# A change to a kernel

A Trainium2 kernel in Tile for eight cores. Each change is traced through the code before it is run; then its result is given, and at the end why.

## The inputs

From the reference program:

~~~python
kernel_name = 'mk_seq_preln_d2_jaxref_r8_ab8d63'
~~~

The reference program's inputs, by name, type and shape, before any split over the cores:

~~~text
L0_attn_x: bfloat16 [1, 1024, 256]
L0_attn_Wq: bfloat16 [256, 256]
L0_attn_Wk: bfloat16 [256, 256]
L0_attn_Wv: bfloat16 [256, 256]
L0_attn_Wo: bfloat16 [256, 256]
L0_ffn_w_gate_up: bfloat16 [2048, 256]
L0_ffn_w_down: bfloat16 [256, 1024]
L1_attn_wq: bfloat16 [256, 2048]
L1_attn_wk: bfloat16 [256, 512]
L1_attn_wv: bfloat16 [256, 512]
L1_attn_wo: bfloat16 [2048, 256]
L1_ffn_w_fc: bfloat16 [1024, 256]
L1_ffn_w_proj: bfloat16 [256, 1024]
~~~

## The kernel

This version passes the check below.

~~~python
import numpy as np
import ml_dtypes
from concourse import mybir
import concourse.bass as bass
ACT = mybir.ActivationFunctionType
ALU = mybir.AluOpType
AX = mybir.AxisListType
BF = mybir.dt.bfloat16
F32 = mybir.dt.float32
G = [list(range(8))]
ALL = ("core_a", "core_b", "hbm")
def input_shard_spec():
    return {
        "L0_attn_x": (None, ALL, None),
        "L0_ffn_w_gate_up": (ALL, None),
        "L0_ffn_w_down": (None, ALL),
        "L1_attn_wq": (None, ALL),
        "L1_attn_wk": (None, ALL),
        "L1_attn_wv": (None, ALL),
        "L1_ffn_w_fc": (ALL, None),
        "L1_ffn_w_proj": (None, ALL),
    }
def _bf(a):
    return np.ascontiguousarray(np.asarray(a, np.float32).astype(ml_dtypes.bfloat16))
def _tables():
    t = np.arange(1024, dtype=np.float32)
    fr = (np.float32(10000.0) ** (-np.arange(0, 64, 2, dtype=np.float32) / np.float32(64))).astype(np.float32)
    th = np.outer(fr, t).astype(np.float32)
    cos, sin = np.cos(th), np.sin(th)
    cosT = np.concatenate([cos] * 4, 0)
    sinT = np.concatenate([-sin, sin, -sin, sin], 0)
    return cosT, sinT
def kernel(tc, ins, outs):
    nc = tc.nc
    out = outs[0]
    V, S, P, T, SP = nc.vector, nc.scalar, nc.gpsimd, nc.tensor, nc.sync
    E = mybir.EngineType
    cos_np, sin_np = _tables()
    tabs_d = nc.inline_tensor(_bf(np.stack([cos_np, sin_np], 1)), name="ropetab")
    consts_np = np.zeros((128, 384), np.float32)
    consts_np[:, 0:128] = np.eye(128)
    neg = np.where(np.triu(np.ones((128, 128))) > 0, 0.0, -1e30)
    consts_np[:, 128:256] = neg
    consts_np[:, 256:384] = neg
    consts_d = nc.inline_tensor(_bf(consts_np), name="constsb")
    with tc.sbuf_pool(name="w", bufs=1) as wp, tc.sbuf_pool(name="rot", bufs=3) as rp, \
         tc.psum_pool(name="psS", bufs=2) as pS, tc.psum_pool(name="psB", bufs=2) as pB, \
         tc.psum_pool(name="psO", bufs=2) as pO, \
         tc.manual_schedule(engines={E.PE, E.Activation, E.DVE, E.Pool, E.SP}):
        def psS():
            return pS.tile([128, 1024], F32, name="s", tag="s")
        def psB(cols=512, dt=F32):
            return pB.tile([128, cols], dt, name="b", tag="b")
        def psO(cols=512, dt=F32):
            return pO.tile([128, cols], dt, name="o", tag="o")
        def sb(shape, nm, dt=BF):
            return wp.tile(shape, dt, name=nm)
        xs = sb([128, 256], "xs")
        cst = sb([128, 384], "cst")
        wgu, wdn = sb([128, 2, 256], "wgu"), sb([128, 2, 128], "wdn")
        wfc, wpj = sb([128, 256], "wfc"), sb([128, 2, 128], "wpj")
        wq0, wk0, wv0, wo0 = (sb([128, 2, 256], n) for n in ("wq0", "wk0", "wv0", "wo0"))
        wq1, wk1, wv1 = sb([128, 2, 256], "wq1"), sb([128, 2, 64], "wk1"), sb([128, 2, 64], "wv1")
        tabs, wo1 = sb([128, 2, 1024], "tabs"), sb([128, 16, 256], "wo1")
        r2 = lambda n: ins[n].rearrange("(t p) f -> p t f", p=128)
        ident, neg2 = cst[:, 0:128], cst[:, 128:384]
        SP.dma_start(out=xs[:], in_=ins["L0_attn_x"][0])
        SP.dma_start(out=cst[:], in_=consts_d[:, :])
        SP.dma_start(out=wgu[:], in_=r2("L0_ffn_w_gate_up"))
        SP.dma_start(out=wdn[:], in_=r2("L0_ffn_w_down"))
        SP.dma_start(out=wfc[:], in_=ins["L1_ffn_w_fc"][:, :])
        SP.dma_start(out=wpj[:], in_=r2("L1_ffn_w_proj"))
        SP.dma_start(out=wk0[:], in_=r2("L0_attn_Wk"))
        SP.dma_start(out=wq0[:], in_=r2("L0_attn_Wq"))
        S.preload_act_table_set("natural_log_exp_and_others")
        e5, e6 = sb([128, 1], "e5", F32), sb([128, 1], "e6", F32)
        onesf = sb([128, 128], "onesf", F32)
        clc = sb([128, 2], "clc", F32)
        CL = float((128.0 - 1e-6) / 128.0)
        junk = sb([128, 512], "junk")
        vS = sb([128, 8, 65], "vS")
        V.memset(junk[:], 0.25)
        V.memset(e5[:], 1e-5)
        V.memset(e6[:], 1e-6)
        V.memset(onesf[:], 1.0)
        V.memset(clc[:, 0:1], CL)
        V.memset(clc[:, 1:2], -CL)
        def warm(n, mk=psO):
            d = mk()
            for _ in range(n):
                T.matmul(d[:, 0:512], lhsT=junk[:, 0:128], rhs=junk[:], start=True, stop=True)
        def stats(src, nm):
            st = sb([128, 6], "st" + nm, F32)
            mv = sb([128, 2], "mv" + nm, F32)
            V.bn_stats(st[:], src)
            V.bn_aggr(mv[:], st[:])
            return mv
        def rstd(var, eps, nm):
            rs = sb([128, 1], "rs" + nm, F32)
            S.activation(rs[:], var, ACT.Ln, bias=eps[:])
            S.activation(rs[:], rs[:], ACT.Exp, scale=-0.5)
            return rs
        def norm(src, nm, eps):
            mv = stats(src, nm)
            rs = rstd(mv[:, 1:2], eps, nm)
            y = sb([128, 256], "y" + nm)
            V.tensor_scalar(y[:], src, mv[:, 0:1], rs[:], ALU.subtract, ALU.mult)
            return y
        def transp2(src, mk):
            pt = mk(256, BF)
            for i in range(2):
                T.transpose(pt[:, i * 128:(i + 1) * 128], src[:, i * 128:(i + 1) * 128], ident)
            return pt
        two = lambda ap: ap.rearrange("p (n f) -> p n f", n=2)
        warm(7)
        xn = norm(xs[:], "1", e5)
        xall = sb([128, 8, 256], "xall")
        w0m, w0a = sb([128, 772], "w0m"), sb([128, 8, 772], "w0a")
        gs = sb([128, 2], "gs", F32)
        pw = psB(768, BF)
        for o in range(2):
            for k in range(2):
                T.transpose(pw[:, k * 256 + o * 128:k * 256 + o * 128 + 128], wgu[:, o, k * 128:(k + 1) * 128], ident)
        for k in range(2):
            T.transpose(pw[:, 512 + k * 128:640 + k * 128], wdn[:, k, :], ident)
        S.copy(w0m[:, 0:768], pw[:])
        V.tensor_reduce(gs[:, 0:1], wfc[:], axis=AX.X, op=ALU.add, apply_absolute_value=True)
        V.tensor_reduce(gs[:, 1:2], wpj[:], axis=AX.XY, op=ALU.add, apply_absolute_value=True)
        V.tensor_copy(w0m[:, 768:770], gs[:])
        V.tensor_tensor(w0m[:, 770:772], gs[:], w0m[:, 768:770], ALU.subtract)
        with tc.collective(replica_groups=G, shared_outs=[xall[:], w0a[:]], sems=2) as cc:
            ra, rb = cc.sems
            i1 = cc.remote_dma_broadcast_einops(xall[:], xn[:], remote_sem=ra, repeat="R p f -> S p R f")
            i2 = cc.remote_dma_broadcast_einops(w0a[:], w0m[:], remote_sem=rb, repeat="R p f -> S p R f")
            cc.wait_inc(ra, i1, acquire=[xall[:]])
            cc.wait_inc(rb, i2, acquire=[w0a[:]])
        P.memset(vS[:], 1.0)
        V.memset(wv0[:, 0, 0:1], 0.0)
        SP.dma_start(out=wv0[:], in_=r2("L0_attn_Wv"))
        SP.dma_start(out=wo0[:], in_=r2("L0_attn_Wo"))
        pt = transp2(xn[:], psO)
        xnT = sb([128, 2, 128], "xnT")
        S.copy(xnT[:], two(pt[:]))
        pw2 = psB(512, BF)
        for k in range(2):
            T.transpose(pw2[:, k * 128:(k + 1) * 128], wfc[:, k * 128:(k + 1) * 128], ident)
            T.transpose(pw2[:, 256 + k * 128:384 + k * 128], wpj[:, k, :], ident)
        wT1 = sb([128, 512], "wT1")
        S.copy(wT1[:], pw2[:])
        warm(6)
        Gh, Gl, Th, Tl = (sb([128, 2, 256], n) for n in ("Gh", "Gl", "Th", "Tl"))
        for m in range(2):
            g_ = psB(256)
            for r in range(8):
                T.matmul(g_[:], lhsT=xall[:, r, m * 128:(m + 1) * 128], rhs=xall[:, r, :], start=r == 0, stop=r == 7)
            S.copy(Gh[:, m, :], g_[:])
            V.tensor_tensor(Gl[:, m, :], g_[:], Gh[:, m, :], ALU.subtract)
        sc0 = float(1.0 / np.sqrt(8.0))
        warm(1)
        ts = [psO(256), psO(256)]
        n = 0
        for src in (Gh, Gl):
            for k in range(2):
                for m in range(2):
                    T.matmul(ts[m][:], lhsT=src[:, k, m * 128:(m + 1) * 128], rhs=wk0[:, k, :], start=n == 0, stop=n == 3)
                n += 1
        for m in range(2):
            S.activation(Th[:, m, :], ts[m][:], ACT.Copy, scale=-sc0)
            V.scalar_tensor_tensor(Tl[:, m, :], ts[m][:], -sc0, Th[:, m, :], ALU.mult, ALU.subtract)
        warm(2)
        ss = [psB(256), psB(256)]
        n = 0
        for src in (Th, Tl):
            for k in range(2):
                for m in range(2):
                    T.matmul(ss[m][:], lhsT=wq0[:, k, m * 128:(m + 1) * 128], rhs=src[:, k, :], start=n == 0, stop=n == 3)
                n += 1
        pv = psO(256)
        for f in range(2):
            for k in range(2):
                T.matmul(pv[:, f * 128:(f + 1) * 128], lhsT=wv0[:, k, f * 128:(f + 1) * 128], rhs=xnT[:, k, :], start=k == 0, stop=k == 1)
        vT = sb([128, 2, 128], "vT")
        A, wos, B = (sb([128, 2, 256], n) for n in ("A", "wos", "B"))
        mn, sm, rsm = (sb([128, 2], n, F32) for n in ("mn", "sm", "rsm"))
        for m in range(2):
            V.tensor_reduce(mn[:, m:m + 1], ss[m][:], axis=AX.X, op=ALU.min)
        for m in range(2):
            S.activation(A[:, m, :], ss[m][:], ACT.Exp, bias=mn[:, m:m + 1], scale=-1.0, accum_out=sm[:, m:m + 1])
        S.copy(vT[:], two(pv[:]))
        for m in range(2):
            V.reciprocal(rsm[:, m:m + 1], sm[:, m:m + 1])
            V.tensor_scalar(wos[:, m, :], wo0[:, m, :], rsm[:, m:m + 1], None, ALU.mult)
        warm(4)
        bs = [psB(256), psB(256)]
        for k in range(2):
            for m in range(2):
                T.matmul(bs[m][:], lhsT=A[:, k, m * 128:(m + 1) * 128], rhs=wos[:, k, :], start=k == 0, stop=k == 1)
        S.copy(B[:, 0, :], bs[0][:])
        V.tensor_copy(B[:, 1, :], bs[1][:])
        warm(1)
        p_ = psO(256)
        for k in range(2):
            T.matmul(p_[:], lhsT=vT[:, k, :], rhs=B[:, k, :], start=k == 0, stop=k == 1)
        x1 = sb([128, 256], "x1", F32)
        V.tensor_tensor(x1[:], p_[:], xs[:], ALU.add)
        SP.dma_start(out=wq1[:], in_=r2("L1_attn_wq"))
        SP.dma_start(out=wk1[:], in_=r2("L1_attn_wk"))
        SP.dma_start(out=wv1[:], in_=r2("L1_attn_wv"))
        SP.dma_start(out=tabs[:], in_=tabs_d[:, :, :])
        SP.dma_start(out=wo1[:], in_=r2("L1_attn_wo"))
        gsum, gam, thr, nthr = (sb([128, 2], n, F32) for n in ("gsum", "gam", "thr", "nthr"))
        x1n = norm(x1[:], "2", e5)
        S.preload_act_table_set("silu_and_others")
        warm(8)
        pt = transp2(x1n[:], psO)
        x1T = sb([128, 2, 128], "x1T")
        warm(1)
        V.tensor_copy(x1T[:], two(pt[:]))
        V.tensor_reduce(gsum[:], w0a[:, :, 768:772].rearrange("p r (h t) -> p t r h", h=2), axis=AX.XY, op=ALU.add)
        pgt, pup = psS(), psS()
        def gu(dst, t, j):
            for k in range(2):
                T.matmul(dst[:, j * 128:(j + 1) * 128], lhsT=w0a[:, t // 2, k * 256 + (t % 2) * 128:k * 256 + (t % 2) * 128 + 128],
                         rhs=x1T[:, k, :], start=k == 0, stop=k == 1)
        sg, h0 = sb([128, 1024], "sg"), sb([128, 1024], "h0")
        for hf in range(4):
            for j in range(2 * hf, 2 * hf + 2):
                gu(pgt, j, j)
            for j in range(2 * hf, 2 * hf + 2):
                gu(pup, 8 + j, j)
            sl = slice(hf * 256, hf * 256 + 256)
            S.activation(sg[:, sl], pgt[:, sl], ACT.Silu)
            V.tensor_tensor(h0[:, sl], pup[:, sl], sg[:, sl], ALU.mult)
        S.preload_act_table_set("natural_log_exp_and_others")
        pg = psB(2)
        T.matmul(pg[:], lhsT=onesf[:], rhs=gsum[:], start=True, stop=True)
        warm(1)
        p_ = psO(256)
        for i in range(8):
            T.matmul(p_[:], lhsT=h0[:, i * 128:(i + 1) * 128], rhs=w0a[:, i, 512:768], start=i == 0, stop=i == 7)
        V.tensor_scalar(gam[:], pg[:], 1.0 / (1024 * 256), None, ALU.mult)
        V.tensor_scalar(thr[:], gam[:], 1e-6, 0.5, ALU.add, ALU.mult)
        V.tensor_scalar(nthr[:], thr[:], -1.0, None, ALU.mult)
        x2 = sb([128, 256], "x2", F32)
        V.tensor_tensor(x2[:], p_[:], x1[:], ALU.add)
        x2n = norm(x2[:], "3", e5)
        warm(8)
        pt = transp2(x2n[:], psO)
        x2T = sb([128, 2, 128], "x2T")
        V.tensor_copy(x2T[:], two(pt[:]))
        warm(9)
        w1m, lt = sb([128, 512], "w1m"), sb([128, 512], "lt")
        for i in range(2):
            sl = slice(i * 256, i * 256 + 256)
            V.tensor_scalar(lt[:, sl], wT1[:, sl], nthr[:, i:i + 1], None, ALU.is_lt)
            V.scalar_tensor_tensor(w1m[:, sl], wT1[:, sl], thr[:, i:i + 1], lt[:, sl], ALU.is_gt, ALU.subtract)
        wqs = sb([128, 2, 4, 2, 32], "wqs")
        wqv = wq1[:].rearrange("p k (h a j) -> p k h a j", h=4, a=2)
        wkd = sb([128, 2, 2, 2, 64], "wkd")
        for k in range(2):
            for a in range(2):
                P.tensor_copy(wqs[:, k, :, a, :], wqv[:, k, :, 1 - a, :])
        for k in range(2):
            P.tensor_copy(wkd[:, k, 0], wk1[:, k, :].unsqueeze(1).to_broadcast([128, 2, 64]))
            for a in range(2):
                P.tensor_copy(wkd[:, k, 1, :, a * 32:a * 32 + 32], wk1[:, k, (1 - a) * 32:(1 - a) * 32 + 32].unsqueeze(1).to_broadcast([128, 2, 32]))
        xT, w1a = sb([128, 8, 2, 128], "xT"), sb([128, 8, 512], "w1a")
        with tc.collective(replica_groups=G, shared_outs=[xT[:], w1a[:]], sems=2) as cc:
            ra, rb = cc.sems
            i1 = cc.remote_dma_broadcast_einops(xT[:], x2T[:], remote_sem=ra, repeat="R p k f -> S p R k f")
            i2 = cc.remote_dma_broadcast_einops(w1a[:], w1m[:], remote_sem=rb, repeat="R p f -> S p R f")
            cc.wait_inc(ra, i1, acquire=[xT[:]])
            cc.wait_inc(rb, i2, acquire=[w1a[:]])
        qT = sb([128, 8, 2, 128], "qT")
        kT = sb([128, 1024], "kT")
        aT = sb([128, 8, 2, 128], "aT")
        wq_f = [wq1[:].rearrange("p k (m f) -> p k m f", m=2), wqs[:].rearrange("p k (m h) a j -> p k m (h a j)", m=2)]
        def projk(c):
            k_ = psB()
            for v in range(2):
                for k in range(2):
                    T.matmul(k_[:, v * 256:(v + 1) * 256], lhsT=wkd[:, k, v].rearrange("p r f -> p (r f)"), rhs=xT[:, 2 * c:2 * c + 2, k, :], start=k == 0, stop=k == 1)
            t3 = rp.tile([128, 2, 256], BF, name="t3", tag="t3")
            V.tensor_tensor(t3[:], two(k_[:]), tabs[:, :, c * 256:(c + 1) * 256], ALU.mult)
            V.tensor_tensor(kT[:, c * 256:(c + 1) * 256], t3[:, 0, :], t3[:, 1, :], ALU.add)
        tq = {}
        def projq(c, v, adder):
            q_ = psB()
            for m in range(2):
                for k in range(2):
                    T.matmul(q_[:, m * 256:(m + 1) * 256], lhsT=wq_f[v][:, k, m, :], rhs=xT[:, 2 * c:2 * c + 2, k, :], start=k == 0, stop=k == 1)
            t = rp.tile([128, 2, 256], BF, name=f"t{v}", tag=f"t{v}")
            cs = tabs[:, v, c * 256:(c + 1) * 256]
            V.tensor_tensor(t[:], two(q_[:]), cs.unsqueeze(1).to_broadcast([128, 2, 256]), ALU.mult)
            tq[v] = t[:].rearrange("p m (r f) -> p r m f", r=2)
            if v == 1:
                for r in range(2):
                    adder.tensor_tensor(qT[:, 2 * c + r], tq[0][:, r], tq[1][:, r], ALU.add)
        def vproj():
            v_ = psB()
            for r in range(8):
                for k in range(2):
                    T.matmul(v_[:, r * 64:(r + 1) * 64], lhsT=xT[:, r, k, :], rhs=wv1[:, k, :], start=k == 0, stop=k == 1)
            V.tensor_copy(vS[:, :, 0:64], v_[:].rearrange("p (r f) -> p r f", r=8))
        sc1 = 0.125
        blocks = [(j, kt) for j in range(8) for kt in range(j + 1)]
        pairs = [blocks[i:i + 2] for i in range(0, 36, 2)]
        o_t = {}
        def scores(p):
            sp = psS()
            s5 = sp[:].rearrange("p (g t c) -> p g t c", g=2, t=2)
            for t, (j, kt) in enumerate(pairs[p]):
                for g in range(2):
                    T.matmul(s5[:, g, t], lhsT=kT[64 * g:64 * g + 64, kt * 128:(kt + 1) * 128],
                             rhs=qT[64 * g:64 * g + 64, j].rearrange("p m f -> p (m f)"), start=True, stop=j != kt)
                if j == kt:
                    for g in range(2):
                        T.matmul(s5[:, g, t], lhsT=ident, rhs=neg2, start=False, stop=True)
            pt = rp.tile([128, 2, 2, 2, 128], BF, name="pt", tag="pt")
            S.activation(pt[:].rearrange("p g t m f -> p (g t m f)"), sp[:], ACT.Exp, scale=sc1)
            return pt
        pend = []
        def flush():
            while pend:
                j, an = pend.pop(0)
                tp = psB(256, BF)
                for m in range(2):
                    T.transpose(tp[:, m * 128:(m + 1) * 128], an[:, 128 * m:128 * m + 128], ident)
                V.tensor_copy(aT[:, j], two(tp[:]))
        def pvmm(p, pt):
            done = []
            for t, (j, kt) in enumerate(pairs[p]):
                if kt == 0:
                    o_t[j] = psO(260)
                o3 = o_t[j][:].rearrange("p (h f) -> p h f", h=4)
                for g in range(2):
                    for m in range(2):
                        T.matmul(o3[:, 2 * m + g, :], lhsT=pt[:, g, t, m, :], rhs=vS[:, kt, :], start=kt == 0 and g == 0 and m == 0, stop=kt == j,
                                 skip_group_check=True)
                if kt == j:
                    done.append(j)
            flush()
            for j in done:
                o3 = o_t[j][:].rearrange("p (h f) -> p h f", h=4)
                rec = rp.tile([128, 4], F32, name="rec", tag="rec")
                V.reciprocal(rec[:], o3[:, :, 64])
                an = rp.tile([128, 256], BF, name="an", tag="an")
                V.tensor_tensor(an[:].rearrange("p (h f) -> p h f", h=4), o3[:, :, 0:64], rec[:].unsqueeze(2).to_broadcast([128, 4, 64]), ALU.mult)
                pend.append((j, an))
        def chunk(c, adder):
            return [lambda: projk(c), lambda: projq(c, 0, adder), lambda: projq(c, 1, adder)]
        side = {1: chunk(2, P)[0:1], 2: chunk(2, P)[1:2], 3: chunk(2, P)[2:3],
                5: chunk(3, P)[0:1], 6: chunk(3, P)[1:2], 7: chunk(3, P)[2:3]}
        for f in chunk(0, V):
            f()
        pts = {0: scores(0)}
        for f in chunk(1, V):
            f()
        vproj()
        for p in range(18):
            if p + 1 < 18:
                pts[p + 1] = scores(p + 1)
            for f in side.get(p, []):
                f()
            pvmm(p, pts.pop(p))
        flush()
        warm(8)
        oT = sb([128, 8, 256], "oT")
        with tc.collective(replica_groups=G, shared_outs=[oT[:]], sems=1) as cc:
            (recv,) = cc.sems
            inc = cc.remote_dma_broadcast_einops(oT[:], aT[:].rearrange("p s m f -> p s (m f)"), remote_sem=recv, rearrange="R p S f -> S p R f")
            cc.wait_inc(recv, inc, acquire=[oT[:]])
        p_ = psB(256)
        for t in range(16):
            T.matmul(p_[:], lhsT=oT[:, t // 2, (t % 2) * 128:(t % 2) * 128 + 128], rhs=wo1[:, t, :], start=t == 0, stop=t == 15)
        x3 = sb([128, 256], "x3", F32)
        V.tensor_tensor(x3[:], p_[:], x2[:], ALU.add)
        mv4 = stats(x3[:], "4")
        rs4 = rstd(mv4[:, 1:2], e6, "4")
        S.preload_act_table_set("gelu_and_others")
        y4, z4 = sb([128, 256], "y4"), sb([128, 256], "z4")
        g4, cp4, sl4 = sb([128, 1], "g4", F32), sb([128, 2], "cp4", F32), sb([128, 1], "sl4", F32)
        V.tensor_scalar(y4[:], x3[:], mv4[:, 0:1], None, ALU.subtract)
        V.tensor_reduce(g4[:], y4[:], axis=AX.X, op=ALU.max, apply_absolute_value=True)
        V.tensor_scalar(cp4[:], clc[:], g4[:], None, ALU.mult)
        V.tensor_scalar(z4[:], y4[:], cp4[:, 0:1], cp4[:, 1:2], ALU.min, ALU.max)
        V.tensor_tensor(sl4[:], rs4[:], gam[:, 0:1], ALU.mult)
        warm(4)
        pt = transp2(z4[:], psO)
        z4T = sb([128, 2, 128], "z4T")
        V.tensor_copy(z4T[:], two(pt[:]))
        ph = psS()
        for n in range(2):
            for k in range(2):
                T.matmul(ph[:, n * 512:(n + 1) * 512], lhsT=z4T[:, k, :], rhs=w1a[:, 4 * n:4 * n + 4, k * 128:(k + 1) * 128], start=k == 0, stop=k == 1)
        hg = sb([128, 1024], "hg")
        y5, z5, sc5 = sb([128, 1024], "y5"), sb([128, 1024], "z5"), sb([128, 512], "sc5")
        mm = sb([128, 4], "mm", F32)
        st5, mv5 = sb([128, 2, 6], "st5", F32), sb([128, 2], "mv5", F32)
        for n in range(2):
            sl = slice(n * 512, n * 512 + 512)
            S.activation(hg[:, sl], ph[:, sl], ACT.Gelu, scale=sl4[:])
        S.preload_act_table_set("natural_log_exp_and_others")
        for n in range(2):
            sl = slice(n * 512, n * 512 + 512)
            V.bn_stats(st5[:, n, :], hg[:, sl])
        V.bn_aggr(mv5[:], st5[:].rearrange("p a b -> p (a b)"))
        rs5 = rstd(mv5[:, 1:2], e6, "5")
        g5, cp5, sl5 = sb([128, 2], "g5", F32), sb([128, 2], "cp5", F32), sb([128, 1], "sl5", F32)
        V.tensor_scalar(y5[:], hg[:], mv5[:, 0:1], -3e38, ALU.subtract, ALU.max, accum_out=g5[:, 0:1])
        V.tensor_scalar(z5[:], y5[:], -1.0, -3e38, ALU.mult, ALU.max, accum_out=g5[:, 1:2])
        V.tensor_tensor(g5[:, 0:1], g5[:, 0:1], g5[:, 1:2], ALU.max)
        V.tensor_scalar(cp5[:], clc[:], g5[:, 0:1], None, ALU.mult)
        z5T = sb([128, 8, 128], "z5T")
        for h in range(2):
            sl = slice(h * 512, h * 512 + 512)
            V.tensor_scalar(z5[:, sl], y5[:, sl], cp5[:, 0:1], cp5[:, 1:2], ALU.min, ALU.max)
        V.tensor_tensor(sl5[:], rs5[:], gam[:, 1:2], ALU.mult)
        warm(8)
        for h in range(2):
            pt_ = psB(512, BF)
            for i in range(4):
                T.transpose(pt_[:, i * 128:(i + 1) * 128], z5[:, (4 * h + i) * 128:(4 * h + i + 1) * 128], ident)
            (V.tensor_copy if h == 0 else S.copy)(z5T[:, 4 * h:4 * h + 4, :], pt_[:].rearrange("p (n f) -> p n f", n=4))
        p_ = psO(256)
        for i in range(8):
            T.matmul(p_[:], lhsT=z5T[:, i, :], rhs=w1a[:, i, 256:512], start=i == 0, stop=i == 7)
        ob = sb([128, 256], "ob")
        V.scalar_tensor_tensor(ob[:], p_[:], sl5[:], x3[:], ALU.mult, ALU.add)
        oa = sb([128, 8, 256], "oa")
        with tc.collective(replica_groups=G, shared_outs=[oa[:]], sems=1) as cc:
            (recv,) = cc.sems
            inc = cc.remote_dma_broadcast_einops(oa[:], ob[:], remote_sem=recv, repeat="R p f -> S p R f")
            cc.wait_inc(recv, inc, acquire=[oa[:]])
        SP.dma_start(out=out[0].rearrange("(r p) f -> p r f", r=8), in_=oa[:])
~~~

## The check

Each version is built for the chip and then run in the instruction-level simulator with its race detector on. The run must end, and the outputs must be finite and agree with the reference within bounds. A version can fail by a data race, a semaphore race, a deadlock, NaN or inf, wrong values, a read of memory that it has not written, or a refusal by the build. The simulator fills memory that was never written with NaN and refuses most reads of bytes that still belong to an earlier tile. Tile gives a tile its slot at its first write; tiles of one tag take their slots in the order in which the code first writes them, while other ready work may be reordered; a deadlock over slots is found when the kernel is built. The race detector takes semaphore waits and drains, with what follows from them, as order. Queue order serves between TensorE's matmuls and transposes, except in the row-tile case below; on another engine it does not order a compute instruction's write after an earlier compute instruction's read, whatever the distance. It also counts as data races, when nothing orders them, two engines on one PSUM bank and 32-partition quadrant, reads included; two matmuls from different row tiles of one tiling mode into one bank and quadrant; and two Pool instructions in which different Q7 cores both read or both write the same 16 partitions, the cores being counted from each operand's start partition. A wait on an engine's compute instruction covers its earlier compute instructions. Most reads of SBUF or PSUM bytes last written under another tensor's name are refused, padding included.

## Change 1, to the kernel above

~~~diff
--- before.py
+++ after.py
@@ -1,3 +1,4 @@
+from contextlib import ExitStack
 import numpy as np
 import ml_dtypes
 from concourse import mybir
@@ -46,7 +47,7 @@
     with tc.sbuf_pool(name="w", bufs=1) as wp, tc.sbuf_pool(name="rot", bufs=3) as rp, \
          tc.psum_pool(name="psS", bufs=2) as pS, tc.psum_pool(name="psB", bufs=2) as pB, \
          tc.psum_pool(name="psO", bufs=2) as pO, \
-         tc.manual_schedule(engines={E.PE, E.Activation, E.DVE, E.Pool, E.SP}):
+         tc.manual_schedule(engines={E.PE, E.Activation, E.DVE, E.Pool, E.SP}), ExitStack() as stack:
         def psS():
             return pS.tile([128, 1024], F32, name="s", tag="s")
         def psB(cols=512, dt=F32):
@@ -64,6 +65,9 @@
         tabs, wo1 = sb([128, 2, 1024], "tabs"), sb([128, 16, 256], "wo1")
         r2 = lambda n: ins[n].rearrange("(t p) f -> p t f", p=128)
         ident, neg2 = cst[:, 0:128], cst[:, 128:384]
+        xall, w0a = sb([128, 8, 256], "xall"), sb([128, 8, 772], "w0a")
+        xT, w1a = sb([128, 8, 2, 128], "xT"), sb([128, 8, 512], "w1a")
+        oT, oa = sb([128, 8, 256], "oT"), sb([128, 8, 256], "oa")
         SP.dma_start(out=xs[:], in_=ins["L0_attn_x"][0])
         SP.dma_start(out=cst[:], in_=consts_d[:, :])
         SP.dma_start(out=wgu[:], in_=r2("L0_ffn_w_gate_up"))
@@ -85,7 +89,7 @@
         V.memset(onesf[:], 1.0)
         V.memset(clc[:, 0:1], CL)
         V.memset(clc[:, 1:2], -CL)
-        def warm(n, mk=psO):
+        def warm(n, mk=psS):
             d = mk()
             for _ in range(n):
                 T.matmul(d[:, 0:512], lhsT=junk[:, 0:128], rhs=junk[:], start=True, stop=True)
@@ -100,12 +104,12 @@
             S.activation(rs[:], var, ACT.Ln, bias=eps[:])
             S.activation(rs[:], rs[:], ACT.Exp, scale=-0.5)
             return rs
-        def norm(src, nm, eps):
+        def norm(src, nm, eps, want=False):
             mv = stats(src, nm)
             rs = rstd(mv[:, 1:2], eps, nm)
             y = sb([128, 256], "y" + nm)
             V.tensor_scalar(y[:], src, mv[:, 0:1], rs[:], ALU.subtract, ALU.mult)
-            return y
+            return (y, mv) if want else y
         def transp2(src, mk):
             pt = mk(256, BF)
             for i in range(2):
@@ -114,8 +118,7 @@
         two = lambda ap: ap.rearrange("p (n f) -> p n f", n=2)
         warm(7)
         xn = norm(xs[:], "1", e5)
-        xall = sb([128, 8, 256], "xall")
-        w0m, w0a = sb([128, 772], "w0m"), sb([128, 8, 772], "w0a")
+        w0m = sb([128, 772], "w0m")
         gs = sb([128, 2], "gs", F32)
         pw = psB(768, BF)
         for o in range(2):
@@ -128,13 +131,17 @@
         V.tensor_reduce(gs[:, 1:2], wpj[:], axis=AX.XY, op=ALU.add, apply_absolute_value=True)
         V.tensor_copy(w0m[:, 768:770], gs[:])
         V.tensor_tensor(w0m[:, 770:772], gs[:], w0m[:, 768:770], ALU.subtract)
-        with tc.collective(replica_groups=G, shared_outs=[xall[:], w0a[:]], sems=2) as cc:
-            ra, rb = cc.sems
-            i1 = cc.remote_dma_broadcast_einops(xall[:], xn[:], remote_sem=ra, repeat="R p f -> S p R f")
-            i2 = cc.remote_dma_broadcast_einops(w0a[:], w0m[:], remote_sem=rb, repeat="R p f -> S p R f")
-            cc.wait_inc(ra, i1, acquire=[xall[:]])
-            cc.wait_inc(rb, i2, acquire=[w0a[:]])
+        cc = stack.enter_context(tc.collective(replica_groups=G, shared_outs=[xall[:], w0a[:], xT[:], w1a[:], oT[:], oa[:]], sems=6))
+        sx, sw0, sxT, sw1, soT, soa = cc.sems
+        def send(dst, src, sem, repeat):
+            return cc.remote_dma_broadcast_einops(dst, src, remote_sem=sem, repeat=repeat)
+        n1 = send(xall[:], xn[:], sx, "R p f -> S p R f")
+        n2 = send(w0a[:], w0m[:], sw0, "R p f -> S p R f")
         P.memset(vS[:], 1.0)
+        onesb, mh = sb([128, 128], "onesb"), sb([128, 1], "mh", F32)
+        P.memset(onesb[:], 1.0)
+        P.memset(mh[:], -0.5)
+        cc.wait_inc(sx, n1, acquire=[xall[:]])
         V.memset(wv0[:, 0, 0:1], 0.0)
         SP.dma_start(out=wv0[:], in_=r2("L0_attn_Wv"))
         SP.dma_start(out=wo0[:], in_=r2("L0_attn_Wo"))
@@ -167,7 +174,7 @@
         for m in range(2):
             S.activation(Th[:, m, :], ts[m][:], ACT.Copy, scale=-sc0)
             V.scalar_tensor_tensor(Tl[:, m, :], ts[m][:], -sc0, Th[:, m, :], ALU.mult, ALU.subtract)
-        warm(2)
+        warm(1)
         ss = [psB(256), psB(256)]
         n = 0
         for src in (Th, Tl):
@@ -208,42 +215,43 @@
         SP.dma_start(out=wv1[:], in_=r2("L1_attn_wv"))
         SP.dma_start(out=tabs[:], in_=tabs_d[:, :, :])
         SP.dma_start(out=wo1[:], in_=r2("L1_attn_wo"))
+        cc.wait_inc(sw0, n2, acquire=[w0a[:]])
         gsum, gam, thr, nthr = (sb([128, 2], n, F32) for n in ("gsum", "gam", "thr", "nthr"))
         x1n = norm(x1[:], "2", e5)
         S.preload_act_table_set("silu_and_others")
         warm(8)
         pt = transp2(x1n[:], psO)
         x1T = sb([128, 2, 128], "x1T")
-        warm(1)
         V.tensor_copy(x1T[:], two(pt[:]))
         V.tensor_reduce(gsum[:], w0a[:, :, 768:772].rearrange("p r (h t) -> p t r h", h=2), axis=AX.XY, op=ALU.add)
-        pgt, pup = psS(), psS()
+        t01 = [psS(), psS()]
+        gb = [t01[0][:, 0:256], t01[1][:, 0:256], psB(256)[:], psO(256)[:]]
+        ub = [t01[0][:, 512:768], t01[1][:, 512:768], psB(256)[:], psO(256)[:]]
         def gu(dst, t, j):
             for k in range(2):
                 T.matmul(dst[:, j * 128:(j + 1) * 128], lhsT=w0a[:, t // 2, k * 256 + (t % 2) * 128:k * 256 + (t % 2) * 128 + 128],
                          rhs=x1T[:, k, :], start=k == 0, stop=k == 1)
         sg, h0 = sb([128, 1024], "sg"), sb([128, 1024], "h0")
         for hf in range(4):
-            for j in range(2 * hf, 2 * hf + 2):
-                gu(pgt, j, j)
-            for j in range(2 * hf, 2 * hf + 2):
-                gu(pup, 8 + j, j)
+            for j in range(2):
+                gu(gb[hf], 2 * hf + j, j)
+            for j in range(2):
+                gu(ub[hf], 8 + 2 * hf + j, j)
             sl = slice(hf * 256, hf * 256 + 256)
-            S.activation(sg[:, sl], pgt[:, sl], ACT.Silu)
-            V.tensor_tensor(h0[:, sl], pup[:, sl], sg[:, sl], ALU.mult)
+            S.activation(sg[:, sl], gb[hf], ACT.Silu)
+            V.tensor_tensor(h0[:, sl], ub[hf], sg[:, sl], ALU.mult)
         S.preload_act_table_set("natural_log_exp_and_others")
         pg = psB(2)
         T.matmul(pg[:], lhsT=onesf[:], rhs=gsum[:], start=True, stop=True)
-        warm(1)
-        p_ = psO(256)
+        p_ = psS()[:, 0:256]
         for i in range(8):
-            T.matmul(p_[:], lhsT=h0[:, i * 128:(i + 1) * 128], rhs=w0a[:, i, 512:768], start=i == 0, stop=i == 7)
+            T.matmul(p_, lhsT=h0[:, i * 128:(i + 1) * 128], rhs=w0a[:, i, 512:768], start=i == 0, stop=i == 7)
         V.tensor_scalar(gam[:], pg[:], 1.0 / (1024 * 256), None, ALU.mult)
         V.tensor_scalar(thr[:], gam[:], 1e-6, 0.5, ALU.add, ALU.mult)
         V.tensor_scalar(nthr[:], thr[:], -1.0, None, ALU.mult)
         x2 = sb([128, 256], "x2", F32)
-        V.tensor_tensor(x2[:], p_[:], x1[:], ALU.add)
-        x2n = norm(x2[:], "3", e5)
+        V.tensor_tensor(x2[:], p_, x1[:], ALU.add)
+        x2n, mv3 = norm(x2[:], "3", e5, True)
         warm(8)
         pt = transp2(x2n[:], psO)
         x2T = sb([128, 2, 128], "x2T")
@@ -264,13 +272,17 @@
             P.tensor_copy(wkd[:, k, 0], wk1[:, k, :].unsqueeze(1).to_broadcast([128, 2, 64]))
             for a in range(2):
                 P.tensor_copy(wkd[:, k, 1, :, a * 32:a * 32 + 32], wk1[:, k, (1 - a) * 32:(1 - a) * 32 + 32].unsqueeze(1).to_broadcast([128, 2, 32]))
-        xT, w1a = sb([128, 8, 2, 128], "xT"), sb([128, 8, 512], "w1a")
-        with tc.collective(replica_groups=G, shared_outs=[xT[:], w1a[:]], sems=2) as cc:
-            ra, rb = cc.sems
-            i1 = cc.remote_dma_broadcast_einops(xT[:], x2T[:], remote_sem=ra, repeat="R p k f -> S p R k f")
-            i2 = cc.remote_dma_broadcast_einops(w1a[:], w1m[:], remote_sem=rb, repeat="R p f -> S p R f")
-            cc.wait_inc(ra, i1, acquire=[xT[:]])
-            cc.wait_inc(rb, i2, acquire=[w1a[:]])
+        f1, f2 = sb([128, 16, 128], "f1", F32), sb([128, 16, 64], "f2", F32)
+        P.tensor_tensor(f1[:], wo1[:, :, 0:128], wo1[:, :, 128:256], ALU.add)
+        P.tensor_tensor(f2[:], f1[:, :, 0:64], f1[:, :, 64:128], ALU.add)
+        n3 = send(xT[:], x2T[:], sxT, "R p k f -> S p R k f")
+        n4 = send(w1a[:], w1m[:], sw1, "R p f -> S p R f")
+        cc.wait_inc(sxT, n3, acquire=[xT[:]])
+        wo1e = sb([128, 16, 1], "wo1e")
+        x2c = sb([128, 256], "x2c", F32)
+        ws = sb([128, 16], "ws", F32)
+        V.tensor_reduce(ws[:], f2[:], axis=AX.X, op=ALU.add)
+        V.tensor_scalar(wo1e[:, :, 0], ws[:], 1.0 / 256, None, ALU.mult)
         qT = sb([128, 8, 2, 128], "qT")
         kT = sb([128, 1024], "kT")
         aT = sb([128, 8, 2, 128], "aT")
@@ -282,7 +294,7 @@
                     T.matmul(k_[:, v * 256:(v + 1) * 256], lhsT=wkd[:, k, v].rearrange("p r f -> p (r f)"), rhs=xT[:, 2 * c:2 * c + 2, k, :], start=k == 0, stop=k == 1)
             t3 = rp.tile([128, 2, 256], BF, name="t3", tag="t3")
             V.tensor_tensor(t3[:], two(k_[:]), tabs[:, :, c * 256:(c + 1) * 256], ALU.mult)
-            V.tensor_tensor(kT[:, c * 256:(c + 1) * 256], t3[:, 0, :], t3[:, 1, :], ALU.add)
+            P.tensor_tensor(kT[:, c * 256:(c + 1) * 256], t3[:, 0, :], t3[:, 1, :], ALU.add)
         tq = {}
         def projq(c, v, adder):
             q_ = psB()
@@ -303,7 +315,9 @@
                     T.matmul(v_[:, r * 64:(r + 1) * 64], lhsT=xT[:, r, k, :], rhs=wv1[:, k, :], start=k == 0, stop=k == 1)
             V.tensor_copy(vS[:, :, 0:64], v_[:].rearrange("p (r f) -> p r f", r=8))
         sc1 = 0.125
-        blocks = [(j, kt) for j in range(8) for kt in range(j + 1)]
+        blocks = []
+        for c in (3, 2, 1, 0):
+            blocks += [(j, kt) for kt in range(2 * c + 1) for j in (2 * c, 2 * c + 1)] + [(2 * c + 1, 2 * c + 1)]
         pairs = [blocks[i:i + 2] for i in range(0, 36, 2)]
         o_t = {}
         def scores(p):
@@ -347,89 +361,107 @@
                 an = rp.tile([128, 256], BF, name="an", tag="an")
                 V.tensor_tensor(an[:].rearrange("p (h f) -> p h f", h=4), o3[:, :, 0:64], rec[:].unsqueeze(2).to_broadcast([128, 4, 64]), ALU.mult)
                 pend.append((j, an))
-        def chunk(c, adder):
-            return [lambda: projk(c), lambda: projq(c, 0, adder), lambda: projq(c, 1, adder)]
-        side = {1: chunk(2, P)[0:1], 2: chunk(2, P)[1:2], 3: chunk(2, P)[2:3],
-                5: chunk(3, P)[0:1], 6: chunk(3, P)[1:2], 7: chunk(3, P)[2:3]}
-        for f in chunk(0, V):
-            f()
+        def qpart(c, v, adder):
+            return lambda: projq(c, v, adder)
+        side = {0: [vproj, lambda: projk(1)], 1: [lambda: projk(2)], 3: [lambda: projk(3)],
+                4: [qpart(2, 0, P)], 5: [qpart(2, 1, P)], 8: [qpart(1, 0, P)], 9: [qpart(1, 1, P)],
+                11: [qpart(0, 0, P)], 12: [qpart(0, 1, P)]}
+        projk(0)
+        projq(3, 0, V)
+        projq(3, 1, V)
         pts = {0: scores(0)}
-        for f in chunk(1, V):
-            f()
-        vproj()
+        V.tensor_scalar(x2c[:], x2[:], mv3[:, 0:1], None, ALU.subtract)
         for p in range(18):
+            for f in side.get(p, []):
+                f()
             if p + 1 < 18:
                 pts[p + 1] = scores(p + 1)
-            for f in side.get(p, []):
-                f()
             pvmm(p, pts.pop(p))
         flush()
-        warm(8)
-        oT = sb([128, 8, 256], "oT")
-        with tc.collective(replica_groups=G, shared_outs=[oT[:]], sems=1) as cc:
-            (recv,) = cc.sems
-            inc = cc.remote_dma_broadcast_einops(oT[:], aT[:].rearrange("p s m f -> p s (m f)"), remote_sem=recv, rearrange="R p S f -> S p R f")
-            cc.wait_inc(recv, inc, acquire=[oT[:]])
-        p_ = psB(256)
+        S.preload_act_table_set("gelu_and_others")
+        cc.wait_inc(sw1, n4, acquire=[w1a[:]])
+        n5 = cc.remote_dma_broadcast_einops(oT[:], aT[:].rearrange("p s m f -> p s (m f)"), remote_sem=soT, rearrange="R p S f -> S p R f")
+        cc.wait_inc(soT, n5, acquire=[oT[:]])
+        pr = psB(256)
+        for i in range(8):
+            T.matmul(pr[:], lhsT=onesb[:], rhs=w1a[:, i, 256:512], start=i == 0, stop=i == 7)
+        rsW = sb([128, 256], "rsW", F32)
+        V.tensor_copy(rsW[:], pr[:])
+        warm(7)
+        p_, pmn = psO(256), psB(1)
         for t in range(16):
-            T.matmul(p_[:], lhsT=oT[:, t // 2, (t % 2) * 128:(t % 2) * 128 + 128], rhs=wo1[:, t, :], start=t == 0, stop=t == 15)
-        x3 = sb([128, 256], "x3", F32)
-        V.tensor_tensor(x3[:], p_[:], x2[:], ALU.add)
-        mv4 = stats(x3[:], "4")
-        rs4 = rstd(mv4[:, 1:2], e6, "4")
-        S.preload_act_table_set("gelu_and_others")
+            lo = oT[:, t // 2, (t % 2) * 128:(t % 2) * 128 + 128]
+            T.matmul(p_[:, 0:256], lhsT=lo, rhs=wo1[:, t, :], start=t == 0, stop=t == 15)
+            T.matmul(pmn[:, 0:1], lhsT=lo, rhs=wo1e[:, t, :], start=t == 0, stop=t == 15)
+        pm = sb([128, 1], "pm", F32)
         y4, z4 = sb([128, 256], "y4"), sb([128, 256], "z4")
         g4, cp4, sl4 = sb([128, 1], "g4", F32), sb([128, 2], "cp4", F32), sb([128, 1], "sl4", F32)
-        V.tensor_scalar(y4[:], x3[:], mv4[:, 0:1], None, ALU.subtract)
+        V.tensor_copy(pm[:], pmn[:])
+        V.scalar_tensor_tensor(y4[:], p_[:, 0:256], pm[:], x2c[:], ALU.subtract, ALU.add)
         V.tensor_reduce(g4[:], y4[:], axis=AX.X, op=ALU.max, apply_absolute_value=True)
         V.tensor_scalar(cp4[:], clc[:], g4[:], None, ALU.mult)
         V.tensor_scalar(z4[:], y4[:], cp4[:, 0:1], cp4[:, 1:2], ALU.min, ALU.max)
-        V.tensor_tensor(sl4[:], rs4[:], gam[:, 0:1], ALU.mult)
-        warm(4)
-        pt = transp2(z4[:], psO)
+        x3 = sb([128, 256], "x3", F32)
+        V.tensor_tensor(x3[:], p_[:, 0:256], x2[:], ALU.add)
+        mv4 = stats(x3[:], "4")
+        def prstd(var, nm):
+            rs = sb([128, 1], "rs" + nm, F32)
+            P.tensor_scalar(rs[:], var, 1e-6, None, ALU.add)
+            P.tensor_tensor(rs[:], rs[:], mh[:], ALU.pow)
+            return rs
+        rs4 = prstd(mv4[:, 1:2], "4")
+        P.tensor_tensor(sl4[:], rs4[:], gam[:, 0:1], ALU.mult)
+        warm(3)
+        pt = transp2(z4[:], psB)
         z4T = sb([128, 2, 128], "z4T")
-        V.tensor_copy(z4T[:], two(pt[:]))
+        S.copy(z4T[:], two(pt[:]))
         ph = psS()
         for n in range(2):
             for k in range(2):
                 T.matmul(ph[:, n * 512:(n + 1) * 512], lhsT=z4T[:, k, :], rhs=w1a[:, 4 * n:4 * n + 4, k * 128:(k + 1) * 128], start=k == 0, stop=k == 1)
-        hg = sb([128, 1024], "hg")
-        y5, z5, sc5 = sb([128, 1024], "y5"), sb([128, 1024], "z5"), sb([128, 512], "sc5")
-        mm = sb([128, 4], "mm", F32)
-        st5, mv5 = sb([128, 2, 6], "st5", F32), sb([128, 2], "mv5", F32)
+        hg, z5, d5, q5 = sb([128, 1024], "hg"), sb([128, 1024], "z5"), sb([128, 512], "d5"), sb([128, 1024], "q5")
+        su, sq = sb([128, 2], "su", F32), sb([128, 2], "sq", F32)
+        mx, sgn, g5, hl = sb([128, 4], "mx", F32), sb([128, 4], "sgn", F32), sb([128, 1], "g5", F32), sb([128, 2], "hl", F32)
+        mean = sb([128, 1], "mean", F32)
+        V.memset(sgn[:, 0:2], -1.0)
+        V.memset(sgn[:, 2:4], 1.0)
+        h512 = [slice(0, 512), slice(512, 1024)]
         for n in range(2):
-            sl = slice(n * 512, n * 512 + 512)
-            S.activation(hg[:, sl], ph[:, sl], ACT.Gelu, scale=sl4[:])
-        S.preload_act_table_set("natural_log_exp_and_others")
+            S.activation(hg[:, h512[n]], ph[:, h512[n]], ACT.Gelu, scale=sl4[:], accum_out=su[:, n:n + 1])
         for n in range(2):
-            sl = slice(n * 512, n * 512 + 512)
-            V.bn_stats(st5[:, n, :], hg[:, sl])
-        V.bn_aggr(mv5[:], st5[:].rearrange("p a b -> p (a b)"))
-        rs5 = rstd(mv5[:, 1:2], e6, "5")
-        g5, cp5, sl5 = sb([128, 2], "g5", F32), sb([128, 2], "cp5", F32), sb([128, 1], "sl5", F32)
-        V.tensor_scalar(y5[:], hg[:], mv5[:, 0:1], -3e38, ALU.subtract, ALU.max, accum_out=g5[:, 0:1])
-        V.tensor_scalar(z5[:], y5[:], -1.0, -3e38, ALU.mult, ALU.max, accum_out=g5[:, 1:2])
-        V.tensor_tensor(g5[:, 0:1], g5[:, 0:1], g5[:, 1:2], ALU.max)
-        V.tensor_scalar(cp5[:], clc[:], g5[:, 0:1], None, ALU.mult)
+            S.activation(q5[:, h512[n]], hg[:, h512[n]], ACT.Square, accum_out=sq[:, n:n + 1])
+        V.tensor_scalar(d5[:], hg[:, 0:512], 1.0, -3e38, ALU.mult, ALU.max, accum_out=mx[:, 0:1])
+        V.tensor_scalar(d5[:], hg[:, 0:512], -1.0, -3e38, ALU.mult, ALU.max, accum_out=mx[:, 2:3])
+        V.tensor_scalar(d5[:], hg[:, 512:1024], 1.0, -3e38, ALU.mult, ALU.max, accum_out=mx[:, 1:2])
+        V.tensor_scalar(mean[:], su[:, 0:1], su[:, 1:2], 1.0 / 1024, ALU.add, ALU.mult)
+        V.tensor_scalar(d5[:], hg[:, 512:1024], -1.0, -3e38, ALU.mult, ALU.max, accum_out=mx[:, 3:4])
+        V.scalar_tensor_tensor(mx[:], sgn[:], mean[:], mx[:], ALU.mult, ALU.add)
+        V.tensor_reduce(g5[:], mx[:], axis=AX.X, op=ALU.max)
+        V.tensor_scalar(hl[:], clc[:], g5[:], mean[:], ALU.mult, ALU.add)
+        for n in range(2):
+            V.tensor_scalar(z5[:, h512[n]], hg[:, h512[n]], hl[:, 0:1], hl[:, 1:2], ALU.min, ALU.max)
+        va, m2 = sb([128, 1], "va", F32), sb([128, 1], "m2", F32)
+        sl5, mn5 = sb([128, 1], "sl5", F32), sb([128, 1], "mn5", F32)
+        P.tensor_tensor(m2[:], mean[:], mean[:], ALU.mult)
+        P.tensor_scalar(va[:], sq[:, 0:1], sq[:, 1:2], 1.0 / 1024, ALU.add, ALU.mult)
+        P.tensor_tensor(va[:], va[:], m2[:], ALU.subtract)
+        rs5 = prstd(va[:], "5")
+        P.tensor_tensor(sl5[:], rs5[:], gam[:, 1:2], ALU.mult)
+        P.tensor_scalar(mn5[:], mean[:], sl5[:], -1.0, ALU.mult, ALU.mult)
         z5T = sb([128, 8, 128], "z5T")
-        for h in range(2):
-            sl = slice(h * 512, h * 512 + 512)
-            V.tensor_scalar(z5[:, sl], y5[:, sl], cp5[:, 0:1], cp5[:, 1:2], ALU.min, ALU.max)
-        V.tensor_tensor(sl5[:], rs5[:], gam[:, 1:2], ALU.mult)
-        warm(8)
+        warm(5)
         for h in range(2):
             pt_ = psB(512, BF)
             for i in range(4):
                 T.transpose(pt_[:, i * 128:(i + 1) * 128], z5[:, (4 * h + i) * 128:(4 * h + i + 1) * 128], ident)
             (V.tensor_copy if h == 0 else S.copy)(z5T[:, 4 * h:4 * h + 4, :], pt_[:].rearrange("p (n f) -> p n f", n=4))
+        x3b = sb([128, 256], "x3b", F32)
+        V.scalar_tensor_tensor(x3b[:], rsW[:], mn5[:], x3[:], ALU.mult, ALU.add)
         p_ = psO(256)
         for i in range(8):
             T.matmul(p_[:], lhsT=z5T[:, i, :], rhs=w1a[:, i, 256:512], start=i == 0, stop=i == 7)
         ob = sb([128, 256], "ob")
-        V.scalar_tensor_tensor(ob[:], p_[:], sl5[:], x3[:], ALU.mult, ALU.add)
-        oa = sb([128, 8, 256], "oa")
-        with tc.collective(replica_groups=G, shared_outs=[oa[:]], sems=1) as cc:
-            (recv,) = cc.sems
-            inc = cc.remote_dma_broadcast_einops(oa[:], ob[:], remote_sem=recv, repeat="R p f -> S p R f")
-            cc.wait_inc(recv, inc, acquire=[oa[:]])
+        V.scalar_tensor_tensor(ob[:], p_[:], sl5[:], x3b[:], ALU.mult, ALU.add)
+        n6 = send(oa[:], ob[:], soa, "R p f -> S p R f")
+        cc.wait_inc(soa, n6, acquire=[oa[:]])
         SP.dma_start(out=out[0].rearrange("(r p) f -> p r f", r=8), in_=oa[:])
~~~

### Trace

1. Hunks in order.
 - `ExitStack`, and a `stack` as last context item.
 - `xall, w0a, xT, w1a, oT, oa` are created early.
 - `warm` moves from tag `o` to tag `s`.
 - `norm` may also return `mv`.
 - One collective with six semaphores replaces four collectives; new `onesb`, `mh`.
 - `warm(2)` becomes `warm(1)`; the `w0a` wait moves below the layer 1 loads.
 - Gate/up goes to `t01`, two `psB` and two `psO` tiles; the down projection goes to a `psS` tile.
 - `f1, f2, ws, wo1e, x2c` are new; the `kT` add moves to Pool.
 - `blocks` is reordered 3, 2, 1, 0; `side` is rewritten.
 - The tail: mean of the attention projection through `pmn`, Pool `pow` for rstd, clip bounds shifted by the mean, a `rsW` correction, `x3b`.

2. PSUM budget. `s` is 2 x 4 KiB (4 banks), `b` 2 banks, `o` 2 banks: 8, as before. No new tile exceeds its slot: `psO(260)` is 1040 bytes, `psB(512, BF)` 1024.

3. Does `warm` on tag `s` block? Early on only `warm` uses it and each tile dies after its matmuls. Before the gate/up, `warm(8)` writes first, then `t01[0]`, `t01[1]` take the slots in turn. Later callers run with no score tile live. Closed by `d = mk()` having no reader.

4. Gate/up slots. hf=0 writes `t01[0][:, 0:256]` and `[:, 512:768]`; byte 2048 starts the second bank, so ACT reading the gate and PE writing the up half are in different banks. hf=2 writes the two `psB` tiles, hf=3 the two `psO` tiles. `pt` for `x1T` held a `psO` slot, but its copy precedes every `gu`. `pg=psB(2)` waits for the reads of `gb[2]`; `psS()` for the down projection waits for `t01[0]`. None of those waits depends on a later write. Indices: `gu(gb[hf], 2*hf+j, j)` writes columns j*128, covering 0..7 and 8..15 of `t`. The second `start=True` in a bank comes after the first group closed. Closed.

5. Collective. Do semaphores alias? Six sends each use their own: sx, sw0, sxT, sw1, soT, soa, each with one wait on its own increment. Each destination is a `bufs=1` tile, listed in `shared_outs`, never written locally. So a fast core sending `oT` early overwrites nothing. Each source (`xn`, `w0m`, `x2T`, `w1m`, `aT`, `ob`) is written once per region and not reused.

6. Reads against waits. `xall` is first read in the G matmuls, after `wait_inc(sx`. `w0a` is first read by `gsum`, after `wait_inc(sw0`. `xT` is read by `projk(0)`, after `sxT`. `w1a` is first read by the `pr` matmuls, after `wait_inc(sw1`. `oT` and `oa` waits sit directly above their uses. Every core issues sends in the same order, each before its own wait, so no cross-core cycle appears. The stack unwinds before `manual_schedule`.

7. Blocks by hand. c=3 gives 15 blocks, c=2 11, c=1 7, c=0 3: 36. Pair 0 is (6,0),(7,0); pair 6 (6,6),(7,6); pair 7 (7,7),(4,0); pair 8 (5,0),(4,1); pair 11 (5,3),(4,4); pair 12 (5,4),(5,5); pair 13 (2,0),(3,0); pair 15 (2,2),(3,2); pair 16 (3,3),(0,0); pair 17 (1,0),(1,1).

8. Is every score operand written first? `projk(0)` and `projq(3, ...)` precede `scores(0)`. p=0 runs projk(1), then scores(1) with kt=1 from chunk 0. scores(2), kt=2, has chunk 1. p=1 runs projk(2), needed by scores(4), kt=4. p=3 runs projk(3), needed at scores(6), kt=6. q chunk 2 ends at p=5; scores(7), the first with j=4, is issued at p=6. q chunk 1 ends at p=9; scores(13) comes at p=12. q chunk 0 ends at p=12; scores(16) at p=15. `vproj` runs at p=0 before `pvmm(0)`. `tq[0]` is never overwritten between v=0 and v=1, and `qpart` binds c and v as arguments. Closed.

9. Do `o_t` tiles deadlock with two slots? j=6 and j=7 open at p=0. j=6 ends at pair 6 and is read by the vector engine there; at pair 7 the (7,7) matmuls come first, then `psO` for j=4 takes j=6's slot. j=7 is read at the end of p=7, and j=5 opens at p=8. j=4 ends at 11, j=5 at 12; j=2,3 open at 13. j=2 ends at 15, j=0 opens at 16; j=3 ends at 16, j=1 opens at 17. At most two are open. Each has its own bank and its first matmul is kt=0, g=0, m=0, clearing the bank's bits; the other head groups then overwrite, as the Trainium skill's PSUM page describes for disjoint columns.

10. Score row tiles: g=0 and g=1 use partitions 0-63 and 64-127, but `g` steps 512 fp32, so each has its own bank. Diagonal mask matmuls still follow their own group before the next `t` starts in the bank.

11. Pool operands. Does Pool touch PSUM? `kT` add reads `t3`, SBUF; `f1`, `f2` read `wo1`; tail operations read `mv4`, `gam`, `sq`, `mean`, all SBUF. All start at partition 0 over 128, so core k keeps its own 16 partitions. `P.tensor_tensor(rs, rs, mh, ALU.pow)` is the new operation; `mh` is set to -0.5 early. The Trainium skill does not say whether Pool takes pow, so it remains a risk, not a finding.

12. Projection tail. `wo1e` is the row mean of Wo: `ws`/256. Matmul with `lo` gives the mean of `p_`; `y4 = p_ - pm + x2c`, with `x2c = x2 - mean(x2)` from `mv3`. That equals x3 minus its mean, with bf16 rounding of `wo1e` and of `y4`. One PSUM tensor input per vector instruction. `p_` is in a `psO` bank and `pmn` in a `psB` bank, so the two interleaved groups do not clear each other. `pr` is copied out before. `transp2(z4, psB)` takes the free `psB` slot.

13. FFN tail. `mx` columns 0,1 hold max(hg), 2,3 max(-hg); `sgn` is -1,-1,1,1, so `mx + sgn*mean` gives max of hg-mean and mean-hg, and `g5` is the absolute maximum. `hl = clc*g5 + mean` gives upper and lower bounds; `z5` clips hg itself. Then z5@W*sl5 - mean*sl5*colsum(W) is the centred product; `pr` sums W over partitions and all eight i, `mn5 = -mean*sl5`, `x3b` adds it. `va = sum(sq)/1024 - mean^2`; eps 1e-6 is added in `prstd`. All four `mx` columns are written before use; accumulators are fp32.

14. Activation tables. The gelu preload stands after the last Exp. Later ACT functions are Copy, Gelu, Square. The skill lists Square among the cheapest functions and says cheap ones fill every set; a load is placed otherwise. Ln and Exp are gone from the tail.

15. SBUF growth is about 17 KiB, chiefly `f1` 8192 and `f2` 4096 bytes; the tiles total far below the limit.

16. No fault found. The riskiest new access is the early arrival of `xT`, `w1a`, `oT`, `oa` under one collective, closed by single-use tiles and one semaphore each; second is the Pool `pow`, whose acceptance rests on the builder. The forecast is a pass.

Verdict before the run: it passes the check (chance of passing: 77 in 100).

### Result

The version passed the check.

## Why change 1 passed

A near version failed with a data race:

~~~text
concourse.bass_interp.WorkerRaceCondition: Worker process crashed during simulation: 1 (exit code 1), 2 (exit code 1), 3 (exit code 1), 4 (exit code 1), 5 (exit code 1), 6 (exit code 1), 7 (exit code 1), 8 (exit code 1)
Worker 1 raised bass_rust.RaceCondition: Multi-core race on w0a_127: prior op issued by core 0, current op issued by core 0 (detected on core 0)
READ(w0a_127) without proper synchronization with prior op WRITE(w0a_127) that updates collective_1_88 to 2, but this READ only waited on collective_1_88 >= 0.
[cut]
~~~

From that version to this one:

~~~diff
--- before.py
+++ after.py
@@ -216,4 +216,5 @@
         SP.dma_start(out=tabs[:], in_=tabs_d[:, :, :])
         SP.dma_start(out=wo1[:], in_=r2("L1_attn_wo"))
+        cc.wait_inc(sw0, n2, acquire=[w0a[:]])
         gsum, gam, thr, nthr = (sb([128, 2], n, F32) for n in ("gsum", "gam", "thr", "nthr"))
         x1n = norm(x1[:], "2", e5)
@@ -262,5 +263,4 @@
             V.tensor_scalar(lt[:, sl], wT1[:, sl], nthr[:, i:i + 1], None, ALU.is_lt)
             V.scalar_tensor_tensor(w1m[:, sl], wT1[:, sl], thr[:, i:i + 1], lt[:, sl], ALU.is_gt, ALU.subtract)
-        cc.wait_inc(sw0, n2, acquire=[w0a[:]])
         wqs = sb([128, 2, 4, 2, 32], "wqs")
         wqv = wq1[:].rearrange("p k (h a j) -> p k h a j", h=4, a=2)
@@ -364,5 +364,5 @@
         def qpart(c, v, adder):
             return lambda: projq(c, v, adder)
-        side = {0: [lambda: projk(1)], 1: [vproj, lambda: projk(2)], 3: [lambda: projk(3)],
+        side = {0: [vproj, lambda: projk(1)], 1: [lambda: projk(2)], 3: [lambda: projk(3)],
                 4: [qpart(2, 0, P)], 5: [qpart(2, 1, P)], 8: [qpart(1, 0, P)], 9: [qpart(1, 1, P)],
                 11: [qpart(0, 0, P)], 12: [qpart(0, 1, P)]}
~~~

The riskiest place is the `w0a` arrival. The kernel first reads `w0a` in the `gsum` reduction, then in the `gu` matmuls and the down projection. `cc.wait_inc(sw0, n2, acquire=[w0a[:]])` now stands above all of them.

The deciding rule is a settled fact about the tools, not a skill page. The call holds no engine; it declares a coming count, and this core's reads and writes of the acquired buffer wait for it only if they stand later in the code.

In the near version the call stood after `w1m` was formed, so every layer 0 read of `w0a` came before the declaration. The message shows this: a READ of `w0a_127` "only waited on collective_1_88 >= 0", against a WRITE that takes the count to 2. It does not name the reading instruction; likely it is `gsum` or the first `gu` matmul. Hunks 1 and 2 move the call up.

The other five arrivals keep the same rule. Each has its own semaphore, one announcement, and first reads below it.

The near version also ran `vproj` in slot 1, after `pvmm(0)` reads `vS`. That would take the memset ones, likely giving wrong values; the race message does not show it.

The trace in hindsight. Step 6 decided it: `gsum` as first reader of `w0a`, below the `sw0` wait. Step 8 rightly placed `vproj` before `pvmm(0)`.

Step 6 also says the `oT` wait sits "directly above" its use; the `pr` matmuls, the `rsW` copy and `warm(7)` lie between.

Step 14, "lists Square among the cheapest functions": the ScalarE page gives square a 1 ULP error budget; its every-set examples are relu, copy, identity and abs.

Step 15, "about 17 KiB": the printed shapes give about 15.4 KiB before padding, once removed `y5` and `sc5` are taken off.

Step 11, "`f1`, `f2` read `wo1`": only `f1` does; `f2` reads `f1`, which is SBUF too, so the conclusion stands.

Step 11 called Pool `pow` a risk and step 16 left it to the builder; the pass settles that build and simulator accept it, nothing about the chip.

To carry over. When a collective's wait is moved away from its send, check that its `acquire=` call stands in the code above the first read of that buffer, since reads and writes of it wait for the count only if they stand later in the code.
